# A change to a kernel

A Trainium2 kernel in raw Bass. Each change is traced through the code before it is run; then its result is given, and at the end why.

## The inputs

From the reference program:

~~~python
kernel_name = 'mk_conv_seq_d2_conv_nchw1024_d26d3c'
~~~

The reference program's inputs, by name, type and shape:

~~~text
x: float32 [2, 1024, 64, 64]
L0_conv_w1: float32 [256, 1024, 1, 1]
L0_conv_g1: float32 [256]
L0_conv_b1: float32 [256]
L0_conv_m1: float32 [256]
L0_conv_v1: float32 [256]
L0_conv_w_off: float32 [18, 256, 3, 3]
L0_conv_b_off: float32 [18]
L0_conv_w2: float32 [256, 256, 3, 3]
L0_conv_g2: float32 [256]
L0_conv_b2: float32 [256]
L0_conv_m2: float32 [256]
L0_conv_v2: float32 [256]
L0_conv_w3: float32 [1024, 256, 1, 1]
L0_conv_g3: float32 [1024]
L0_conv_b3: float32 [1024]
L0_conv_m3: float32 [1024]
L0_conv_v3: float32 [1024]
L1_conv_Wt: float32 [512, 1024]
L1_conv_Wp: float32 [512, 1024]
L1_conv_Wg: float32 [512, 1024]
L1_conv_Wz: float32 [1024, 512]
L1_conv_gn_w: float32 [1024]
L1_conv_gn_b: float32 [1024]
~~~

## The kernel

This version passes the check below. Parts that the changes do not touch are left out, as marked.

~~~python
import concourse.bass as bass
from concourse import mybir
import math
fp32 = mybir.dt.float32
f32r = mybir.dt.float32r
i32 = mybir.dt.int32
ALU = mybir.AluOpType
ACT = mybir.ActivationFunctionType
AX = mybir.AxisListType
IMGS, CIN, CMID, SIDE, CP = 2, 1024, 256, 64, 512
PIX = SIDE * SIDE
NPX = 512
CHUNKS = PIX // NPX
ALLC = IMGS * CHUNKS
ROWS = NPX // SIDE
TILES = NPX // 128
KIN, KMID, KCP = CIN // 128, CMID // 128, CP // 128
TAPS = 9
NOFF = 2 * TAPS
HEAD, FOOT = 128, 192
OFFM = 2 * 3 * NOFF
EPS = 1e-5
VC = TAPS * CMID
VGROUPS = [(j * 512, min(VC, j * 512 + 512)) for j in range(5)]
HALF = PIX // 256
WIDE = (TAPS, TAPS)
GAMMA = 0.0001
ALPHA2 = [(math.sqrt((2.0 * GAMMA) ** o / math.factorial(o) * math.exp(-2.0 * GAMMA))) ** 2 for o in range(3)]
PAIRS = IMGS * PIX // 256
UNITS = PAIRS * TAPS
PADS = sum((7 if w else 0) + (3 if w < TAPS else 0) for w in WIDE)
GD = 3
GROUPS = 3 * KCP
XR = 3
ZRING = 71
ZT = KIN * CHUNKS
ORDER = (0, 5, 1, 6, 2, 7, 3, 8, 4)
def tap(u):
    return ORDER[u % TAPS]
def gathers(u):
    return 1 if tap(u) < WIDE[u // TAPS // (PAIRS // IMGS)] else 2
WIDER_FROM = 66
def slot_of(u, i):
    if i and u < WIDER_FROM:
        return u % GD
    return (u - WIDER_FROM if i else u) % (GD + 1)
def slot_user(u, i):
    return max((v for v in range(max(u - 2 * GD, 0), u) if slot_of(v, i) == slot_of(u, i)), default=None)
def gather_count(u, i):
    return sum(gathers(v) for v in range(u + 1) if slot_of(v, i) == slot_of(u, i))
ALONE = 5
def shared(p):
    return p >= ALONE
def prod_count(u):
    return u + 1 - ALONE * TAPS
def corner(u, c):
    return 2 + (c if gathers(u) == 1 else (0, 2, 1, 3)[c])
def f_points():
    ends, n = [], 0
    for s in range(ALLC + 2):
        for point in range(7):
            if s == 9 and point > 2 or 10 <= s <= 16 and point not in (0, 4) or s == 17 and point < 6:
                n += 1
            ends.append(n)
    return ends
def p_points(start):
    ends, n = [], start
    for c in range(ALLC):
        first = n
        for q in range(GROUPS):
            n = min(UNITS, first + 2 * TAPS * (q + 1) // GROUPS)
            ends.append(n)
    return ends
F_ENDS = f_points()
P_ENDS = p_points(F_ENDS[-1])
ENDS = F_ENDS + P_ENDS
def sums_due(k):
    return [p for p in range(PAIRS) for e in [next(i for i, n in enumerate(ENDS) if n >= TAPS * p + TAPS)] if e + 2 == k]
TAB_OPS = 22
FIN_LAG = 4
def at_least(eng, sem, value):
    if value > 0:
        eng.wait_ge(sem, value)
def product(nc, out, wh, wl, xh, xl, first, last):
    nc.tensor.matmul(out, wh, xh, start=first, stop=False)
    nc.tensor.matmul(out, wh, xl, start=False, stop=False)
    return nc.tensor.matmul(out, wl, xh, start=False, stop=last)
class Memory:
    def __init__(self, nc):
        self.nc = nc
        self.at = 8320
    def put(self, name, shape, dt=fp32, at=None):
        size = 4
        for n in shape[1:]:
            size *= n
        if at is None:
            at = self.at
            self.at += (size + 31) // 32 * 32
        return self.nc.alloc_sbuf_tensor_at(name, shape, dt, offset=at)
    def region(self, size):
        at = self.at
        self.at += size
        return at
def program(nc, d):
    m = Memory(nc)
    KB = 1024
    G_AT = m.region(24 * KB)
    G = [[m.put(f"g{i}_{j}", [128, 4, CMID], at=G_AT + 4 * KB * (2 * j + i)) for j in range(GD)] for i in range(2)]
    A_AT = m.region(8 * KB)
    A = m.put("a", [128, 4, CMID], at=A_AT)
    G[0].append(m.put("g0_3", [128, 4, CMID], at=A_AT + 4 * KB))
    AO_AT = m.region(2 * KB)
    AO = m.put("ao", [128, 2, CMID], at=AO_AT)
    TBL = [m.put(f"tbl{i}", [128, 2, TAPS, 6]) for i in range(3)]
    IDENT = m.put("ident", [128, 128])
    ONES = m.put("ones", [128, 128])
# ... lines 117 to 119 left out
    EPSC = m.put("eps", [128, 1])
    GSUM = [m.put(f"gsum{i}", [128, CHUNKS * KCP]) for i in range(IMGS)]
    SUMS = [m.put(f"sums{i}", [128, 2, KCP]) for i in range(IMGS)]
    TOT, COEF = [m.put(f"tot{i}", [128, 3]) for i in range(IMGS)], [m.put(f"coef{i}", [128, 3]) for i in range(IMGS)]
    GN = m.put("gn", [128, 2, KIN])
    FA, FB = [m.put(f"fa{i}", [128, KIN]) for i in range(IMGS)], [m.put(f"fb{i}", [128, KIN]) for i in range(IMGS)]
    FIN = [m.put(f"fin{i}", [128, 6]) for i in range(IMGS)]
    R1 = m.region(16 * KB)
    W1H, W1L = (m.put(n, [128, KIN * CMID], f32r, at=R1 + i * 8 * KB) for i, n in enumerate(("w1h", "w1l")))
    R2 = m.region(36 * KB)
    XIN = [m.put(f"xin{i}", [128, 2, NPX], at=R2 + 4 * KB * i) for i in range(XR)]
    XH = [m.put(f"xh{i}", [128, 2, NPX], f32r, at=R2 + 4 * KB * (XR + i)) for i in range(XR)]
    XL = [m.put(f"xl{i}", [128, 2, NPX], f32r, at=R2 + 4 * KB * (2 * XR + i)) for i in range(XR)]
    R3 = m.region(54 * KB)
    W2H, W2L = (m.put(n, [128, KMID, VC], f32r, at=R3 + i * 18 * KB) for i, n in enumerate(("w2h", "w2l")))
    VB = [m.put(f"vb{i}", [128, TAPS, CMID], at=R3 + 36 * KB + 9 * KB * i) for i in range(2)]
    R5 = m.region(30 * KB)
    O1H = [m.put(f"o1h{i}", [128, KMID, ROWS + 2, SIDE], f32r, at=R5 + 5 * KB * i) for i in range(3)]
    O1L = [m.put(f"o1l{i}", [128, KMID, ROWS + 2, SIDE], f32r, at=R5 + 5 * KB * (3 + i)) for i in range(3)]
    O1F = m.put("o1f", [128, KMID, NPX])
    Y = [m.put(f"y{i}", [OFFM, ROWS, SIDE]) for i in range(3)]
    WO = m.put("wo", [128, 6, 54])
    WOA, WOB = m.put("woa", [128, 6, OFFM], f32r), m.put("wob", [128, 6, OFFM], f32r)
    SEL = m.put("sel", [OFFM, 3, NOFF])
    BASE = m.put("base", [128, 2 * HALF, NOFF])
    BOFF = m.put("boff", [128, HALF, NOFF])
    BASEI = m.put("basei", [128, IMGS, HALF, TAPS])
    OFFS = m.put("offs", [128, HALF, NOFF])
    POS, FLF, GTT = (m.put(n, [128, HALF, NOFF]) for n in ("pos", "flf", "gtt"))
    FLI = m.put("fli", [128, HALF, NOFF], i32)
    TAB = m.put("tab", [128, HALF, TAPS, 6])
    W1R = m.put("w1r", [128, KIN * CMID], at=G_AT)
    W2R = m.put("w2r", [128, KMID, VC], at=G_AT + 8 * KB)
    W3H, W3L = (m.put(n, [128, KMID, CIN], f32r, at=R1 + i * 8 * KB) for i, n in enumerate(("w3h", "w3l")))
    XF = m.put("xf", [128, KIN, NPX], at=R2)
    wl_at = [R2 + 16 * KB, R2 + 24 * KB] + [R3 + 8 * KB * i for i in range(6)] + [R5 + 40 * KB, R5 + 48 * KB, None, R5 + 60 * KB + 128]
    WLH = [m.put(f"wlh{i}", [128, KIN, 128], f32r, at=R2 + 32 * KB if at is None else at) for i, at in enumerate(wl_at)]
    WLL = [m.put(f"wll{i}", [128, KIN, 128], f32r, at=R5 + 56 * KB if at is None else at + 4 * KB) for i, at in enumerate(wl_at)]
    TS = m.put("ts", [128, NPX], at=R3 + 48 * KB)
    GS = m.put("gs", [128, NPX], at=R3 + 50 * KB)
    ACL = m.put("acl", [128, 2, CMID], at=R3 + 52 * KB)
    X1H, X1L = (m.put(n, [128, KIN, NPX], f32r, at=R5 + 16 * KB * i) for i, n in enumerate(("x1h", "x1l")))
    O2H, O2L = (m.put(n, [128, KMID, NPX], f32r, at=R5 + 32 * KB + 4 * KB * i) for i, n in enumerate(("o2h", "o2l")))
    STAGE_AT = [R5 + 68 * KB + 128, R5 + 60 * KB + 128, R5 + 64 * KB + 128]
    STAGE = [m.put(f"stage{i}", [128, 1024], at=at) for i, at in enumerate(STAGE_AT)]
    G[1].append(m.put("g1_3", [128, 4, CMID], at=STAGE_AT[0]))
    WZH, WZL = m.put("wzh", [128, KIN, KCP, 128], f32r, at=R1), m.put("wzl", [128, KIN, KCP, 128], f32r, at=G_AT)
    XB = [m.put(f"xb{i}", [128, 2, NPX], at=G_AT + 16 * KB + 4 * KB * i) for i in range(2)]
    TB = m.put("tb", [128, KCP, NPX], at=A_AT)
    YH, YL = (m.put(n, [128, KCP, NPX], f32r, at=R2 + 8 * KB * i) for i, n in enumerate(("yh", "yl")))
    UB = [m.put(f"ub{i}", [128, NPX], at=R5 + 32 * KB + 2 * KB * i) for i in range(2)]
    z_at = [at + 2 * KB * i for g in range(GROUPS) for at in (wl_at[g] or R2 + 32 * KB, wl_at[g] + 4 * KB if wl_at[g] else R5 + 56 * KB) for i in range(2)]
    z_at += [R5 + 2 * KB * i for i in range(16)] + [R5 + 36 * KB, R5 + 38 * KB, R3 + 48 * KB, R3 + 50 * KB, R3 + 52 * KB, AO_AT, STAGE_AT[0]]
    Z = [m.put(f"z{i}", [128, NPX], at=at) for i, at in enumerate(z_at)]
    ZST = m.put("zst", [128, CHUNKS * KIN, 6], at=STAGE_AT[0] + 2 * KB)
    XT = XB + [m.put(f"xt{i}", [128, 2, NPX], at=at + 4 * KB * (i % 4)) for i, at in enumerate([R1] * 4 + [G_AT] * 4 + [R2] * 4)]
    BANK = [nc.alloc_psum_tensor(f"bank{i}", [128, NPX], fp32) for i in range(8)]
    ACC, OB = BANK[0:2], [BANK[i] for i in (0, 1, 5, 6)]
    RING = [BANK[i] for i in (2, 3, 4, 7)]
    YP, OP = BANK[5], BANK[6]
    TR = BANK[5:7]
    ZB = [BANK[i] for i in (2, 3, 4, 7, 5, 6)]
    PT, PM = BANK[0], BANK[1]
    used = []
    def sem(name):
        used.append(nc.alloc_semaphore(name))
        return used[-1]
    def sems(name, n):
        return [sem(f"{name}{i}") for i in range(n)]
    w1_in, w2_in = sems("w1_in", 4), sems("w2_in", KMID)
    wo_in, bn_in, tabc_in, cst_in = (sem(n) for n in ("wo_in", "bn_in", "tabc_in", "cst_in"))
# ... lines 191 to 198 left out
    tab_chain, tab_done, tab_out = sem("tab_chain"), sem("tab_done"), sem("tab_out")
    tbl_in, g_in, g_used = sems("tbl_in", 3), [sems(f"g{i}_in", GD + 1) for i in range(2)], sems("g_used", 2)
    prod_done, a_done, half_done, fold_done, ao_out = sem("prod_done"), sems("a_done", 2), sem("half_done"), sem("fold_done"), sem("ao_out")
    st_in, wh_done, wl_done = sems("st_in", 3), sem("wh_done"), sem("wl_done")
    acl_in, tr_done, o2_done, o2h_done, o2l_done = sem("acl_in"), sem("tr_done"), sem("o2_done"), sem("o2h_done"), sem("o2l_done")
    xf_in, w3_done, xr_done, x1_done, x1_out = sems("xf_in", 2), sem("w3_done"), sem("xr_done"), sem("x1_done"), sems("x1_out", 2)
    x1h_done, x1l_done, k_done, mm_done = sem("x1h_done"), sem("x1l_done"), sem("k_done"), sem("mm_done")
    gs_done, pg_done, ppg_done, ts_done, t_out = sem("gs_done"), sem("pg_done"), sem("ppg_done"), sem("ts_done"), sem("t_out")
    sums_set, tot_done, totp_done, coef_done = sem("sums_set"), sem("tot_done"), sem("totp_done"), sem("coef_done")
    t_in, u_done, u2_done, yh_done, yl_done = sem("t_in"), sem("u_done"), sem("u2_done"), sem("yh_done"), sem("yl_done")
    z_done, z_ev, y_used, stat_done, ag_done = sem("z_done"), sem("z_ev"), sem("y_used"), sem("stat_done"), sem("ag_done")
    dev_done = sem("dev_done")
    mu_done, var_done, fin_chain, fstd_done, fin_ready = sem("mu_done"), sem("var_done"), sem("fin_chain"), sem("fstd_done"), sem("fin_ready")
    xb_in, sum_done, o_done, out_done = sems("xb_in", len(XT)), sem("sum_done"), sem("o_done"), sems("out_done", 8)
    x_v = d["x"].rearrange("i (k p) n -> i p k n", p=128)
    out_v = d["out"].rearrange("i (k p) n -> i p k n", p=128)
    def stores(img):
        return 2 if WIDE[img] in (0, TAPS) and WIDE[img] else 3 if WIDE[img] else 1
    def vb_count(tiles, b):
        return 16 * sum(stores(i // (CHUNKS * TILES)) for i in range(b, tiles, 2))
    def halo_h_count(s):
        return 2 * sum(1 for i in range(s + 1) if i % CHUNKS)
    def halo_l_count(s):
        return 2 * (s + 1) + 2 * sum(1 for i in range(s + 1) if i % CHUNKS == CHUNKS - 1)
    def stage_count(w):
        return sum(1 for i in range(w + 1) if stage_slot(i) == stage_slot(w))
    def stage_slot(w):
        return w % 3 if w < 2 + GROUPS - 1 else 0
    def stage_user(w):
        return max((i for i in range(w) if stage_slot(i) == stage_slot(w)), default=None)
    def x1_slot(j):
        return j % 2 if j < ZT // 2 else (j - ZT // 2) % len(XT)
    def x1_before(j):
        return max((i + 1 for i in range(j) if x1_slot(i) == x1_slot(j)), default=0)
    def x1_count(j):
        return sum(1 for i in range(j + 1) if x1_slot(i) == x1_slot(j))
    def weight_view(w, w3, wl, wz):
        if w < 2:
            return w3[:, w, :]
        if w < 2 + GROUPS:
            return wl[w - 2][:].rearrange("p k c -> p (k c)")
        at = 2 * (w - 2 - GROUPS)
        return wz[:, at:at + 2].rearrange("p m k c -> p (m k c)")
    def weight_high(w):
        return weight_view(w, W3H, WLH, WZH)
    def weight_low(w):
        return weight_view(w, W3L, WLL, WZL)
    with nc.Block() as block:
        @block.sync
        def _(sp):
            def load_x(i):
                s, q = divmod(i, 4)
                at_least(sp, xl_done, i - XR + 1)
                sp.dma_start(XIN[i % XR][:], x_v[s // CHUNKS][:, 2 * q:2 * q + 2, s % CHUNKS * NPX:(s % CHUNKS + 1) * NPX]).then_inc(x_in[i % XR], 16)
            def store_v(s, t):
                tile = TILES * s + t
                img, b = s // CHUNKS, tile % 2
                px = (s % CHUNKS) * NPX + 128 * t
                w = WIDE[img]
                sp.wait_ge(v_ev, 5 * (tile + 1))
# ... lines 259 to 267 left out
            def stage(w):
                if stage_user(w) is not None:
                    sp.wait_ge(wl_done, stage_user(w) + 1)
                src = d["w3"][:, w * CIN:(w + 1) * CIN] if w < 2 else d["wl1"][:, (w - 2) * 1024:(w - 1) * 1024] if w < 2 + GROUPS else \
                    d["wz"][:, (w - 2 - GROUPS) * 1024:(w - 1 - GROUPS) * 1024]
                sp.dma_start(STAGE[stage_slot(w)][:], src).then_inc(st_in[stage_slot(w)], 16)
# ... lines 274 to 301 left out
            def table(i):
                img, h = divmod(i, 2)
                sp.wait_ge(tab_done, i + 1)
                sp.dma_start(d["tbl"][img][:, HALF * h:HALF * h + HALF], TAB[:]).then_inc(tab_out, 16)
            for i in range(XR, 2 * XR):
                load_x(i)
            for s in range(ALLC + 1):
# ... lines 309 to 319 left out
                if s:
                    for t in range(TILES):
                        store_v(s - 1, t)
                        if t == 0 and 4 * s + 2 * XR + 3 < 4 * ALLC:
# ... lines 324 to 328 left out
            def load_xf(n, h):
                if n == 0:
                    sp.wait_ge(x_used, 4 * ALLC)
                else:
                    sp.wait_ge(x1l_done, KIN * (n - 1) + 4 * h + 4)
                    sp.wait_ge(x1_out[h], 16 * n)
                src = x_v[n // CHUNKS][:, 4 * h:4 * h + 4, n % CHUNKS * NPX:(n % CHUNKS + 1) * NPX]
                sp.dma_start(XF[:, 4 * h:4 * h + 4, :], src).then_inc(xf_in[h], 16)
            def load_acl(p):
                if p == 0:
                    for b in range(2):
                        sp.wait_ge(vb_out[b], vb_count(TILES * ALLC, b))
                sp.wait_ge(ao_out, 16 * (p + 1))
                at_least(sp, tr_done, 2 * p)
                sp.dma_start(ACL[:], d["acc"][p]).then_inc(acl_in, 16)
            for h in range(2):
                load_xf(0, h)
            load_acl(0)
            for w in range(7, 9):
                stage(w)
            load_acl(1)
            for w in range(9, 12):
                stage(w)
            def load_t(zc):
                sp.wait_ge(t_out, 16 * KCP * (zc + 1))
                at_least(sp, yl_done, KCP * zc)
                sp.dma_start(TB[:], d["t"][zc]).then_inc(t_in, 16)
            for c in range(ALLC):
                n = c + 1
                if c == 0:
                    stage(12)
                if n < ALLC:
                    load_acl(2 * n)
                    for h in range(2):
                        load_xf(n, h)
                    load_acl(2 * n + 1)
                else:
                    sp.wait_ge(fold_done, PAIRS)
                    sp.wait_ge(ao_out, 16 * PAIRS)
                    sp.wait_ge(tr_done, TILES * ALLC)
                    load_t(0)
                    for w in range(2 + GROUPS, 6 + GROUPS):
                        stage(w)
                if c == 0:
                    table(3)
                    stage(13)
            def load_x1(j):
                slot = x1_slot(j)
                at_least(sp, sum_done, 2 * x1_before(j))
                sp.dma_start(XT[slot][:], d["x1"][j // 4][:, 2 * (j % 4):2 * (j % 4) + 2, :]).then_inc(xb_in[slot], 16)
            def store_out(i):
                n, k = i // KIN % CHUNKS, i % KIN
                sp.wait_ge(o_done, i + 1)
                at_least(sp, out_done[i % 8], 16 * (i // 8))
                sp.dma_start(out_v[i // (KIN * CHUNKS)][:, k, n * NPX:(n + 1) * NPX], Z[i % ZRING][:]).then_inc(out_done[i % 8], 16)
            for zc in range(1, CHUNKS + 1):
                load_t(zc)
            for h in range(2):
                sp.wait_ge(x1_out[h], 16 * ALLC)
            for j in range(2):
                load_x1(j)
            load_t(CHUNKS + 1)
            for i in range(ZT):
                store_out(i)
                if i % 2 and i // 2 + 2 < ZT // 2 + 2:
                    load_x1(i // 2 + 2)
                if i % KIN == 3 and CHUNKS + 2 + i // KIN < ALLC:
                    load_t(CHUNKS + 2 + i // KIN)
            sp.wait_ge(z_done, IMGS * ZT)
            for j in range(ZT // 2 + 2, ZT // 2 + len(XT)):
                load_x1(j)
            for i in range(ZT, IMGS * ZT):
                store_out(i)
                j = i // 2 + len(XT)
                if i % 2 and j < ZT:
                    load_x1(j)
            for b in range(8):
                sp.wait_ge(out_done[b], 16 * IMGS * ZT // 8)
        @block.gpsimd
        def _(pool):
            nc.gpsimd.memset(AO[:], 0.0).then_inc(pad_set, 1)
            def load_tbl(p):
                img, k = divmod(p, PAIRS // IMGS)
                pool.wait_ge(tab_out, 16 * (2 * img + k // (HALF // 2) + 1))
                at_least(pool, fold_done, p - 2)
                pool.dma_start(TBL[p % 3][:], d["tbl"][img][:, 2 * k:2 * k + 2]).then_inc(tbl_in[p % 3], 16)
            for u in range(UNITS):
                p, t = divmod(u, TAPS)
                img = p // (PAIRS // IMGS)
                if u == 0:
                    for b in range(2):
                        pool.wait_ge(vb_out[b], vb_count(TILES * CHUNKS, b))
                    pool.wait_ge(pad_out, 16 * PADS)
                    load_tbl(0)
                    load_tbl(1)
                if p == PAIRS // IMGS and t == 0:
                    for b in range(2):
                        pool.wait_ge(vb_out[b], vb_count(TILES * ALLC, b))
                if t == 0:
                    pool.wait_ge(tbl_in[p % 3], 16 * (p // 3 + 1))
                for i in (1, 0):
                    g, slot = g_in[i][slot_of(u, i)], G[i][slot_of(u, i)]
                    if u == WIDER_FROM + GD:
                        pool.wait_ge(wl_done, 2 + GROUPS)
                    if slot_user(u, i) is not None:
                        pool.wait_ge(g_used[i], slot_user(u, i) + 1)
                    at = TBL[p % 3][:].bitcast(i32)
                    if gathers(u) == 1:
                        pool.indirect_dma_start(slot[:].rearrange("p a c -> p (a c)"), None, d["vwide"][img],
                                                bass.IndirectOffsetOnAxis(ap=at[:, i, tap(u), 0:1], axis=0)).then_inc(g, 16)
                    else:
                        for y in range(2):
                            pool.indirect_dma_start(slot[:, 2 * y:2 * y + 2, :].rearrange("p a c -> p (a c)"), None, d["vone"][img],
                                                    bass.IndirectOffsetOnAxis(ap=at[:, i, tap(u), y:y + 1], axis=0)).then_inc(g, 16)
                if t == 4 and p + 2 < PAIRS:
                    load_tbl(p + 2)
        @block.scalar
        def _(act):
            def gather(u):
                p, t = divmod(u, TAPS)
                if t == 0:
                    act.wait_ge(tbl_in[p % 3], 16 * (p // 3 + 1))
                slot = G[1][slot_of(u, 1)]
                act.wait_ge(g_in[1][slot_of(u, 1)], 16 * gather_count(u, 1))
                for c in range(4):
                    w = corner(u, c)
                    ins = nc.scalar.activation(slot[:, c, :], slot[:, c, :], ACT.Copy, scale=TBL[p % 3][:, 1, tap(u), w:w + 1])
                ins.then_inc(prod_done, 1)
            def store_sums(k):
                for p in sums_due(k):
                    act.wait_ge(fold_done, p + 1)
                    act.dma_start(d["acc"][p], AO[:]).then_inc(ao_out, 16)
            def split_high(w):
                act.wait_ge(st_in[stage_slot(w)], 16 * stage_count(w))
                if w == 0:
                    act.wait_ge(x_used, 4 * ALLC)
                if w == 4:
                    act.wait_ge(v_done, 5 * TILES * ALLC)
                if w == 8:
                    for b in range(2):
                        act.wait_ge(vb_out[b], vb_count(TILES * ALLC, b))
                if w == 10:
                    act.wait_ge(op_done, ALLC)
# ... lines 472 to 477 left out
            def x_high(i):
                act.wait_ge(x_in[i % XR], 16 * (i // XR + 1))
                at_least(act, x_used, i - XR + 1)
                nc.scalar.activation(XH[i % XR][:], XIN[i % XR][:], ACT.Copy).then_inc(xh_done, 1)
            def o1(s):
# ... lines 483 to 497 left out
            def v_evict(s, t):
                tile = TILES * s + t
                at_least(act, vb_out[tile % 2], vb_count(tile, tile % 2))
                for j, (lo, hi) in enumerate(VGROUPS):
                    act.wait_ge(v_done, 5 * tile + j + 1)
                    nc.scalar.activation(VB[tile % 2][:].rearrange("p t c -> p (t c)")[:, lo:hi], RING[(5 * tile + j) % 4][:, 0:hi - lo], ACT.Copy).then_inc(v_ev, 1)
# ... lines 504 to 556 left out
            def o2(n):
                act.wait_ge(tr_done, TILES * (n + 1))
                for k in range(KMID):
                    nc.scalar.activation(TR[k][:], TR[k][:], ACT.Relu, bias=BI2[:, k:k + 1], scale=SC2[:, k:k + 1]).then_inc(o2_done, 1)
                if n == 0:
                    act.wait_ge(op_done, ALLC)
                at_least(act, w3_done, KIN * n)
                for k in range(KMID):
                    act.wait_ge(o2_done, KMID * n + k + 1)
                    nc.scalar.activation(O2H[:, k, :], TR[k][:], ACT.Copy).then_inc(o2h_done, 1)
            def x1(n, k):
                act.wait_ge(xr_done, KIN * n + k + 1)
                nc.scalar.activation(XF[:, k, :], XF[:, k, :], ACT.Relu, bias=BI3[:, k:k + 1]).then_inc(x1_done, 1)
            def x1_high(n, k):
                if n and k < KIN - 1:
                    act.wait_ge(k_done, (KIN - 1) * (n - 1) + k + 1)
                elif n:
                    act.wait_ge(mm_done, GROUPS * n)
                act.wait_ge(x1_done, KIN * n + k + 1)
                nc.scalar.activation(X1H[:, k, :], XF[:, k, :], ACT.Copy).then_inc(x1h_done, 1)
            def g_evict(j):
                act.wait_ge(mm_done, 3 * j + 1)
                at_least(act, ppg_done, j)
                if j == 0:
                    for b in range(2):
                        act.wait_ge(vb_out[b], vb_count(TILES * ALLC, b))
                n = j % (CHUNKS * KCP)
                nc.scalar.activation(GS[:], RING[3 * j % 4][:], ACT.Copy, accum_out=GSUM[j // (CHUNKS * KCP)][:, n:n + 1]).then_inc(gs_done, 1)
            def t_evict(j):
                act.wait_ge(mm_done, 3 * j + 3)
                at_least(act, t_out, 16 * j)
                nc.scalar.activation(TS[:], RING[(3 * j + 2) % 4][:], ACT.Copy).then_inc(ts_done, 1)
            def store_t(j):
                act.wait_ge(ts_done, j + 1)
                act.dma_start(d["t"][j // KCP][:, j % KCP, :], TS[:]).then_inc(t_out, 16)
            def store_x1(n, h):
                act.wait_ge(x1_done, KIN * n + 4 * h + 4)
                act.dma_start(d["x1"][n][:, 4 * h:4 * h + 4, :], XF[:, 4 * h:4 * h + 4, :]).then_inc(x1_out[h], 16)
            def p_gather(c, q, first):
                i = GROUPS * c + q
                at = P_ENDS[i - 1] if i else F_ENDS[-1]
                for u in range(at, min(at + 1, P_ENDS[i])) if first else range(at + 1, P_ENDS[i]):
                    if shared(u // TAPS):
                        gather(u)
            def y_scale(zc, k):
                img = zc // CHUNKS
                act.wait_ge(t_in, 16 * (zc + 1))
                act.wait_ge(coef_done, img + 1)
                at_least(act, u2_done, KCP * zc + k - 1)
                nc.scalar.activation(UB[k % 2][:], TB[:, k, :], ACT.Identity, bias=COEF[img][:, 1:2], scale=COEF[img][:, 2:3]).then_inc(u_done, 1)
            def y_high(zc, k):
                act.wait_ge(u2_done, KCP * zc + k + 1)
                if zc == 0 and k == 0:
                    for h in range(2):
                        act.wait_ge(x1_out[h], 16 * ALLC)
                    act.wait_ge(x1l_done, KIN * ALLC)
                if zc and k < KCP - 1:
                    act.wait_ge(y_used, (KCP - 1) * (zc - 1) + k + 1)
                elif zc:
                    act.wait_ge(z_done, KIN * zc)
                nc.scalar.activation(YH[:, k, :], TB[:, k, :], ACT.Identity, bias=COEF[zc // CHUNKS][:, 0:1]).then_inc(yh_done, 1)
            o2(0)
            for k in range(KIN):
# ... lines 620 to 626 left out
            for c in range(ALLC):
                n = c + 1
                for q in range(10):
# ... lines 630 to 648 left out
                    if n == ALLC and q == 4:
                        for k in range(KCP):
                            y_scale(0, k)
                        for k in range(KCP):
                            y_high(0, k)
# ... lines 654 to 660 left out
                for q in (10, 11):
                    if n < ALLC:
                        for k in range(4 * (q - 10), 4 * (q - 10) + 4):
                            x1_high(n, k)
                    store_sums(len(F_ENDS) + GROUPS * c + q)
                    p_gather(c, q, True)
                    p_gather(c, q, False)
            t_evict(KCP * ALLC - 1)
            store_t(KCP * ALLC - 1)
            def z_evict(i):
                act.wait_ge(z_done, i + 1)
                if i == 3 * KIN * KCP // 2:
                    act.wait_ge(t_out, 16 * KCP * ALLC)
                if i >= ZRING:
                    act.wait_ge(out_done[(i - ZRING) % 8], 16 * ((i - ZRING) // 8 + 1))
                nc.scalar.activation(Z[i % ZRING][:], ZB[i % 6][:], ACT.Copy).then_inc(z_ev, 1)
            def fin_std(img):
                act.wait_ge(var_done, img + 1)
                nc.scalar.activation(FIN[img][:, 4:5], PM[:, 2 * img + 1:2 * img + 2], ACT.Sqrt, scale=1.0 / 128, bias=EPSC[:]).then_inc(fstd_done, 1)
            def fin(i):
                act.wait_ge(sum_done, i + 1)
                nc.scalar.activation(Z[i % ZRING][:], Z[i % ZRING][:], ACT.Identity, bias=FB[i // ZT][:, i % KIN:i % KIN + 1]).then_inc(o_done, 1)
            for i in range(IMGS * ZT):
                zc, k = divmod(i, KIN)
                if zc + 1 < ALLC and k == KIN - 2:
                    for kk in range(KCP):
                        y_high(zc + 1, kk)
                z_evict(i)
                if zc + 1 < ALLC and k < KCP:
                    y_scale(zc + 1, k)
                if i == ZT + FIN_LAG - 1:
                    fin_std(0)
                if i >= ZT + FIN_LAG:
                    fin(i - ZT - FIN_LAG)
            for i in range(ZT - FIN_LAG, ZT):
                fin(i)
            fin_std(1)
            for i in range(ZT, IMGS * ZT):
                fin(i)
        @block.vector
        def _(v):
            def add_products(u, t, p, h):
                slot = G[1][slot_of(u, 1)][:].rearrange("p a c -> p (a c)")
                acc = A[:, 2:4, :].rearrange("p a c -> p (a c)")
                steps = (TAPS - 1) * (p - ALONE) + t
                if t == 0 and h == 1:
                    return
                if h == 0:
                    v.wait_ge(prod_done, prod_count(u))
                if t == 0:
                    at_least(v, fold_done, p)
                    nc.vector.tensor_tensor(acc, slot[:, 0:2 * CMID], slot[:, 2 * CMID:4 * CMID], ALU.add).then_inc(g_used[1], 1)
                elif h == 0:
                    v.wait_ge(g_used[1], u)
                    nc.vector.tensor_tensor(acc, acc, slot[:, 0:2 * CMID], ALU.add).then_inc(half_done, 1)
                else:
                    v.wait_ge(half_done, steps)
                    nc.vector.tensor_tensor(acc, acc, slot[:, 2 * CMID:4 * CMID], ALU.add).then_inc(g_used[1], 1)
            def corner_sum(u, i, c, t, p):
                slot, w = G[i][slot_of(u, i)], corner(u, c)
# ... lines 721 to 723 left out
                if t == 0 and c < 2:
                    at_least(v, fold_done, p)
                    nc.vector.tensor_scalar(acc, slot[:, c, :], scale, None, ALU.mult).then_inc(a_done[i], 1)
                    return
                if c == 1:
                    v.wait_ge(g_used[i], u)
                else:
                    at_least(v, a_done[i], 3 * u + (0, None, 1, 2)[c])
                ins = nc.vector.scalar_tensor_tensor(out=acc, in0=slot[:, c, :], scalar=scale, in1=acc, op0=ALU.mult, op1=ALU.add)
                if c < 3:
                    ins.then_inc(a_done[i], 1)
                else:
                    ins.then_inc(g_used[i], 1)
            def gather(u):
                p, t = divmod(u, TAPS)
                if t == 0:
                    v.wait_ge(tbl_in[p % 3], 16 * (p // 3 + 1))
                if shared(p):
                    for c in range(3):
                        corner_sum(u, 0, c, t, p)
                    add_products(u, t, p, 0)
                    corner_sum(u, 0, 3, t, p)
                    add_products(u, t, p, 1)
                else:
                    for c in range(4):
                        for i in range(2):
                            corner_sum(u, i, c, t, p)
                if t == TAPS - 1:
                    fold(p, u)
            def fold(p, u):
                if p == 0:
                    v.wait_ge(pad_out, 16 * PADS)
                at_least(v, ao_out, 16 * p)
                v.wait_ge(a_done[0], 3 * u + 3)
                v.wait_ge(g_used[0], u + 1)
                nc.vector.tensor_tensor(AO[:, 0, :], A[:, 0, :], A[:, 1, :], ALU.add)
                v.wait_ge(g_used[1], u + 1)
                if not shared(p):
                    v.wait_ge(a_done[1], 3 * u + 3)
                nc.vector.tensor_tensor(AO[:, 1, :], A[:, 2, :], A[:, 3, :], ALU.add).then_inc(fold_done, 1)
            def f_gather(s, point):
                i = 7 * s + point
                for u in range(F_ENDS[i - 1] if i else 0, F_ENDS[i]):
                    gather(u)
            def p_gather(c, q, first):
                i = GROUPS * c + q
                at = P_ENDS[i - 1] if i else F_ENDS[-1]
                for u in range(at, min(at + 1, P_ENDS[i])) if first else range(at + 1, P_ENDS[i]):
                    gather(u)
            def split_low(w):
                v.wait_ge(wh_done, w + 1)
                nc.vector.tensor_tensor(weight_low(w), STAGE[stage_slot(w)][:], weight_high(w).bitcast(fp32), ALU.subtract).then_inc(wl_done, 1)
            def x_low(i):
                v.wait_ge(xh_done, i + 1)
                nc.vector.tensor_tensor(XL[i % XR][:], XIN[i % XR][:], XH[i % XR][:].bitcast(fp32), ALU.subtract).then_inc(xl_done, 1)
# ... lines 779 to 798 left out
                def link(ins):
                    nonlocal count
                    count += 1
                    ins.then_inc(tab_chain, 1)
                    v.wait_ge(tab_chain, count)
# ... lines 804 to 850 left out
            for i, (sc, bi, bn) in enumerate(((SC1, BI1, BN1), (SC2, BI2, BN2), (SC3, BI3, BN3))):
                v.wait_ge(bn_chain, 4 + i if i == 0 else 6)
                nc.vector.tensor_tensor(bi[:], sc[:], bn[:, 2, :], ALU.mult).then_inc(bi_step, 1)
            for i, (bi, bn) in enumerate(((BI1, BN1), (BI2, BN2), (BI3, BN3))):
                v.wait_ge(bi_step, i + 1)
                nc.vector.tensor_tensor(bi[:], bn[:, 1, :], bi[:], ALU.subtract).then_inc(bn_chain, 1)
            for s in range(ALLC + 2):
# ... lines 858 to 882 left out
                if s >= 2:
                    at = (s - 2) % 4 * TILES
                    v.wait_ge(op_done, s - 1)
                    nc.vector.tensor_copy(OFFS[:, at:at + TILES, :], OP[:, 0:TILES * NOFF].rearrange("p (t o) -> p t o", o=NOFF)).then_inc(off_done, 1)
                f_gather(s, 5)
                if s % 4 == 1 and 5 <= s < ALLC:
# ... lines 889 to 892 left out
            def o2_low(n):
                for k in range(KMID):
                    v.wait_ge(o2h_done, KMID * n + k + 1)
                    nc.vector.tensor_tensor(O2L[:, k, :], TR[k][:], O2H[:, k, :].bitcast(fp32), ALU.subtract).then_inc(o2l_done, 1)
            def residual(n, k):
                v.wait_ge(w3_done, KIN * n + k + 1)
                v.wait_ge(xf_in[k // 4], 16 * (n + 1))
                nc.vector.scalar_tensor_tensor(out=XF[:, k, :], in0=OB[k % 4][:], scalar=SC3[:, k:k + 1], in1=XF[:, k, :],
                                               op0=ALU.mult, op1=ALU.add).then_inc(xr_done, 1)
            def x1_low(n, k):
                v.wait_ge(x1h_done, KIN * n + k + 1)
                nc.vector.tensor_tensor(X1L[:, k, :], XF[:, k, :], X1H[:, k, :].bitcast(fp32), ALU.subtract).then_inc(x1l_done, 1)
            def taylor(j):
                img, o = j // (CHUNKS * KCP), j % KCP
                p = RING[(3 * j + 1) % 4]
                v.wait_ge(gs_done, j + 1)
                v.wait_ge(mm_done, 3 * j + 2)
                at_least(v, ppg_done, j)
                nc.vector.tensor_tensor_reduce(out=GS[:], in0=p[:], in1=GS[:], scale=1.0, scalar=SUMS[img][:, 0, o:o + 1], op0=ALU.mult,
                                               op1=ALU.add, accum_out=SUMS[img][:, 0, o:o + 1]).then_inc(pg_done, 1)
                v.wait_ge(pg_done, j + 1)
                nc.vector.tensor_tensor_reduce(out=GS[:], in0=p[:], in1=GS[:], scale=1.0, scalar=SUMS[img][:, 1, o:o + 1], op0=ALU.mult,
                                               op1=ALU.add, accum_out=SUMS[img][:, 1, o:o + 1]).then_inc(ppg_done, 1)
            def totals(img):
                v.wait_ge(gs_done, CHUNKS * KCP * (img + 1))
                v.wait_ge(ppg_done, CHUNKS * KCP * (img + 1))
                nc.vector.reduce_sum(TOT[img][:, 0:1], GSUM[img][:], AX.X)
                nc.vector.reduce_sum(TOT[img][:, 1:3], SUMS[img][:], AX.X).then_inc(tot_done, 1)
            def coefficients(img):
                v.wait_ge(totp_done, img + 1)
                for i in range(3):
                    ins = nc.vector.tensor_scalar(COEF[img][:, i:i + 1], PT[:, 3 * img + i:3 * img + i + 1], ALPHA2[i], None, ALU.mult)
                ins.then_inc(coef_done, 1)
            def y_square(zc, k):
                v.wait_ge(u_done, KCP * zc + k + 1)
                nc.vector.tensor_tensor(TB[:, k, :], UB[k % 2][:], TB[:, k, :], ALU.mult).then_inc(u2_done, 1)
            def y_low(zc, k):
                v.wait_ge(yh_done, KCP * zc + k + 1)
                nc.vector.scalar_tensor_tensor(out=YL[:, k, :], in0=TB[:, k, :], scalar=COEF[zc // CHUNKS][:, 0:1], in1=YH[:, k, :].bitcast(fp32),
                                               op0=ALU.add, op1=ALU.subtract).then_inc(yl_done, 1)
            v.wait_ge(sums_set, IMGS)
            o2_low(0)
# ... lines 935 to 976 left out
            def stats(i):
                v.wait_ge(z_ev, i + 1)
                nc.vector.bn_stats(ZST[:, i % ZT, :], Z[i % ZRING][:]).then_inc(stat_done, 1)
            def fin_mean(img):
                f = FIN[img]
                v.wait_ge(stat_done, ZT * (img + 1))
                nc.vector.bn_aggr(f[:, 0:2], ZST[:]).then_inc(ag_done, 1)
                v.wait_ge(mu_done, img + 1)
                nc.vector.tensor_scalar(f[:, 2:3], PM[:, 2 * img:2 * img + 1], 1.0 / 128, None, ALU.mult).then_inc(fin_chain, 1)
                v.wait_ge(fin_chain, 6 * img + 1)
                nc.vector.tensor_tensor(f[:, 3:4], f[:, 0:1], f[:, 2:3], ALU.subtract).then_inc(fin_chain, 1)
                v.wait_ge(fin_chain, 6 * img + 2)
                nc.vector.tensor_tensor(f[:, 3:4], f[:, 3:4], f[:, 3:4], ALU.mult).then_inc(fin_chain, 1)
                v.wait_ge(fin_chain, 6 * img + 3)
                nc.vector.tensor_tensor(f[:, 3:4], f[:, 3:4], f[:, 1:2], ALU.add).then_inc(dev_done, 1)
            def fin_scale(img):
                f = FIN[img]
                v.wait_ge(fstd_done, img + 1)
                nc.vector.reciprocal(f[:, 5:6], f[:, 4:5]).then_inc(fin_chain, 1)
                v.wait_ge(fin_chain, 6 * img + 4)
                nc.vector.tensor_scalar(FA[img][:], GN[:, 0, :], f[:, 5:6], None, ALU.mult).then_inc(fin_chain, 1)
                v.wait_ge(fin_chain, 6 * img + 5)
                nc.vector.tensor_scalar(FB[img][:], FA[img][:], f[:, 2:3], None, ALU.mult).then_inc(fin_chain, 1)
                v.wait_ge(fin_chain, 6 * img + 6)
                nc.vector.tensor_tensor(FB[img][:], GN[:, 1, :], FB[img][:], ALU.subtract).then_inc(fin_ready, 1)
                v.wait_ge(fin_ready, img + 1)
            def add_x1(i):
                j, k = i // 2, i % KIN
                v.wait_ge(xb_in[x1_slot(j)], 16 * x1_count(j))
                nc.vector.scalar_tensor_tensor(out=Z[i % ZRING][:], in0=Z[i % ZRING][:], scalar=FA[i // ZT][:, k:k + 1], in1=XT[x1_slot(j)][:, i % 2, :],
                                               op0=ALU.mult, op1=ALU.add).then_inc(sum_done, 1)
            v.wait_ge(cst_in, 48)
            for i in range(IMGS * ZT):
                zc, k = divmod(i, KIN)
                if zc + 1 < ALLC and k == KIN - 2:
                    for kk in range(KCP):
                        y_low(zc + 1, kk)
                if i == 2:
                    coefficients(1)
                if i == ZT:
                    fin_mean(0)
                stats(i)
                if zc + 1 < ALLC and k < KCP:
                    y_square(zc + 1, k)
                if i == ZT + FIN_LAG - 1:
                    fin_scale(0)
                if i >= ZT + FIN_LAG:
                    add_x1(i - ZT - FIN_LAG)
            for i in range(ZT - FIN_LAG, ZT):
                add_x1(i)
            fin_mean(1)
            fin_scale(1)
            for i in range(ZT, IMGS * ZT):
                add_x1(i)
        @block.tensor
        def _(pe):
            def conv1(s, q):
                i = 4 * s + q
                if s == 0:
                    pe.wait_ge(w1l_done, q + 1)
                elif q == 0:
                    pe.wait_ge(o1_done, KMID * s)
                pe.wait_ge(xl_done, i + 1)
                for kk in range(2):
                    k = 2 * q + kk
                    for c in range(KMID):
                        at = k * CMID + 128 * c
                        last = product(nc, ACC[c][:], W1H[:, at:at + 128], W1L[:, at:at + 128], XH[i % XR][:, kk, :], XL[i % XR][:, kk, :], k == 0, k == KIN - 1)
                last.then_inc(x_used, 1)
            def taps(s, t):
                tile, r = TILES * s + t, s % 3
                if tile == 0:
                    pe.wait_ge(w2l_done, KMID)
                if t == 0:
                    pe.wait_ge(o1l_done, KMID * (s + 1))
                px = (1 + 2 * t) * SIDE
                for j, (lo, hi) in enumerate(VGROUPS):
                    count = 5 * tile + j
                    at_least(pe, v_ev, count - 3)
                    for k in range(KMID):
                        oh, ol = (o[r][:, k].rearrange("p r c -> p (r c)")[:, px:px + 128] for o in (O1H, O1L))
# ... lines 1058 to 1062 left out
            def offsets(s):
                r, after = s % 3, s + 1 if s % CHUNKS < CHUNKS - 1 else s
                if s == 0:
                    pe.wait_ge(wol_done, 1)
                at_least(pe, halo_h, halo_h_count(after))
                pe.wait_ge(halo_l, halo_l_count(after))
                at_least(pe, y_done, s)
# ... lines 1070 to 1075 left out
            def select(s):
                pe.wait_ge(ys_done, s + 1)
                at_least(pe, off_done, s)
                for t in range(TILES):
                    for dx in range(3):
                        last = nc.tensor.matmul(OP[:, t * NOFF:(t + 1) * NOFF], Y[dx][:].rearrange("p r c -> p (r c)")[:, 128 * t:128 * t + 128],
                                                SEL[:, dx, :], start=dx == 0, stop=dx == 2)
                last.then_inc(op_done, 1)
# ... lines 1084 to 1098 left out
            def transposes(n, i):
                if n == 0 and i == 0:
                    pe.wait_ge(cst_in, 48)
                    pe.wait_ge(off_done, ALLC)
                if i == 0:
                    at_least(pe, xr_done, KIN * n)
                if i % 2 == 0:
                    pe.wait_ge(acl_in, 16 * (2 * n + i // 2 + 1))
                for k in range(KMID):
                    last = nc.tensor.transpose(TR[k][:, 128 * i:128 * i + 128], ACL[:, i % 2, 128 * k:128 * k + 128], IDENT[:])
                last.then_inc(tr_done, 1)
            def expand(n, o):
                if n == 0 and o == 0:
                    pe.wait_ge(wl_done, 2)
                    pe.wait_ge(o1_done, KMID * ALLC)
                if o == 0:
                    pe.wait_ge(o2l_done, KMID * (n + 1))
                if n == CHUNKS + 1 and o == 0:
                    pe.wait_ge(coef_done, 1)
                at_least(pe, xr_done, KIN * n + o - 3)
                for k in range(KMID):
                    last = product(nc, OB[o % 4][:], W3H[:, k, 128 * o:128 * o + 128], W3L[:, k, 128 * o:128 * o + 128], O2H[:, k, :], O2L[:, k, :], k == 0, k == KMID - 1)
                last.then_inc(w3_done, 1)
            def ring_free(j):
                if j >= 4:
                    pe.wait_ge((gs_done, ppg_done, ts_done)[(j - 4) % 3], (j - 4) // 3 + 1)
            def project(c, q, k):
                wh, wl = WLH[q][:, k, :], WLL[q][:, k, :]
                return product(nc, RING[(GROUPS * c + q) % 4][:], wh, wl, X1H[:, k, :], X1L[:, k, :], k == 0, k == KIN - 1)
            def sum_over_partitions(img):
                pe.wait_ge(tot_done, img + 1)
                nc.tensor.matmul(PT[:, 3 * img:3 * img + 3], ONES[:], TOT[img][:], start=True, stop=True).then_inc(totp_done, 1)
# ... lines 1131 to 1165 left out
            def z_product(i, k):
                o = i % KIN
                return product(nc, ZB[i % 6][:], WZH[:, o, k, :], WZL[:, o, k, :], YH[:, k, :], YL[:, k, :], k == 0, k == KCP - 1)
            def z_pair(zc, i):
                for t in (i, i + 1):
                    at_least(pe, z_ev, t - 5)
                for k in range(KCP):
                    pe.wait_ge(yl_done, KCP * zc + k + 1)
                    a, b = z_product(i, k), z_product(i + 1, k)
                    if i % KIN and k < KCP - 1:
                        b.then_inc(y_used, 1)
                a.then_inc(z_done, 1)
                b.then_inc(z_done, 1)
            def partition_mean(img):
                pe.wait_ge(ag_done, img + 1)
                nc.tensor.matmul(PM[:, 2 * img:2 * img + 1], ONES[:], FIN[img][:, 0:1], start=True, stop=True).then_inc(mu_done, 1)
            def partition_var(img):
                pe.wait_ge(dev_done, img + 1)
                nc.tensor.matmul(PM[:, 2 * img + 1:2 * img + 2], ONES[:], FIN[img][:, 3:4], start=True, stop=True).then_inc(var_done, 1)
# ... lines 1185 to 1210 left out
def build(nc, d):
    def dram(name, shape):
        return nc.dram_tensor(name, shape, fp32, kind="Internal").ap()
    d["vwide"] = [dram(f"vwide{i}", [HEAD + w * PIX + FOOT, 2 * CMID]) if w else None for i, w in enumerate(WIDE)]
    d["vone"] = [dram(f"vone{i}", [HEAD + (TAPS - w) * PIX + FOOT, CMID]) if w < TAPS else None for i, w in enumerate(WIDE)]
    d["tbl"] = [dram(f"tbl_d{i}", [128, 2 * HALF, TAPS, 6]) for i in range(IMGS)]
    d["acc"] = [dram(f"acc{p}", [128, 2, CMID]) for p in range(PAIRS)]
    d["x1"] = [dram(f"x1_{n}", [128, KIN, NPX]) for n in range(ALLC)]
    d["t"] = [dram(f"t{n}", [128, KCP, NPX]) for n in range(ALLC)]
    program(nc, d)
def kernel(**inputs):
# ... lines 1222 to 1226 left out
    F = np.float32
    def per_part(a):
        return np.ascontiguousarray(a.reshape(-1, 128, a.shape[-1]).transpose(1, 0, 2))
    def chan(*vs):
        return np.ascontiguousarray(np.stack([v.reshape(-1, 128).T for v in vs], 1))
# ... lines 1232 to 1255 left out
    d = {k: nc.dram_tensor("in_" + k, v.shape, mybir.dt.from_np(v.dtype), kind="ExternalInput").ap() for k, v in arrays.items()}
    d["out"] = nc.dram_tensor("out", (IMGS, CIN, PIX), fp32, kind="ExternalOutput").ap()
# ... lines 1258 to 1261 left out
~~~

## The check

Each version is built for the chip and then run in the instruction-level simulator with its race detector on. The run must end, and the outputs must be finite and agree with the reference within bounds. A version can fail by a data race, a semaphore race, a deadlock, NaN or inf, wrong values, a read of memory that it has not written, or a refusal by the build. The simulator fills memory that was never written with NaN and refuses most reads of bytes that still belong to an earlier tile.

## Change 1, to the kernel above

~~~diff
--- before.py
+++ after.py
@@ -32,7 +32,7 @@
 GD = 3
 GROUPS = 3 * KCP
 XR = 3
-ZRING = 71
+ZRING = 69
 ZT = KIN * CHUNKS
 ORDER = (0, 5, 1, 6, 2, 7, 3, 8, 4)
 def tap(u):
@@ -77,7 +77,8 @@
 def sums_due(k):
     return [p for p in range(PAIRS) for e in [next(i for i, n in enumerate(ENDS) if n >= TAPS * p + TAPS)] if e + 2 == k]
 TAB_OPS = 22
-FIN_LAG = 4
+def adds_by(x):
+    return max(0, min(64, 3 * (x - 3) // 2, x + 4))
 def at_least(eng, sem, value):
     if value > 0:
         eng.wait_ge(sem, value)
@@ -164,12 +165,12 @@
     STAGE = [m.put(f"stage{i}", [128, 1024], at=at) for i, at in enumerate(STAGE_AT)]
     G[1].append(m.put("g1_3", [128, 4, CMID], at=STAGE_AT[0]))
     WZH, WZL = m.put("wzh", [128, KIN, KCP, 128], f32r, at=R1), m.put("wzl", [128, KIN, KCP, 128], f32r, at=G_AT)
-    XB = [m.put(f"xb{i}", [128, 2, NPX], at=G_AT + 16 * KB + 4 * KB * i) for i in range(2)]
+    XB = [m.put(f"xb{i}", [128, 2, NPX], at=at) for i, at in enumerate((G_AT + 16 * KB, G_AT + 20 * KB, R3 + 48 * KB))]
     TB = m.put("tb", [128, KCP, NPX], at=A_AT)
     YH, YL = (m.put(n, [128, KCP, NPX], f32r, at=R2 + 8 * KB * i) for i, n in enumerate(("yh", "yl")))
     UB = [m.put(f"ub{i}", [128, NPX], at=R5 + 32 * KB + 2 * KB * i) for i in range(2)]
     z_at = [at + 2 * KB * i for g in range(GROUPS) for at in (wl_at[g] or R2 + 32 * KB, wl_at[g] + 4 * KB if wl_at[g] else R5 + 56 * KB) for i in range(2)]
-    z_at += [R5 + 2 * KB * i for i in range(16)] + [R5 + 36 * KB, R5 + 38 * KB, R3 + 48 * KB, R3 + 50 * KB, R3 + 52 * KB, AO_AT, STAGE_AT[0]]
+    z_at += [R5 + 2 * KB * i for i in range(16)] + [R5 + 36 * KB, R5 + 38 * KB, R3 + 52 * KB, AO_AT, STAGE_AT[0]]
     Z = [m.put(f"z{i}", [128, NPX], at=at) for i, at in enumerate(z_at)]
     ZST = m.put("zst", [128, CHUNKS * KIN, 6], at=STAGE_AT[0] + 2 * KB)
     XT = XB + [m.put(f"xt{i}", [128, 2, NPX], at=at + 4 * KB * (i % 4)) for i, at in enumerate([R1] * 4 + [G_AT] * 4 + [R2] * 4)]
@@ -227,7 +228,7 @@
     def stage_user(w):
         return max((i for i in range(w) if stage_slot(i) == stage_slot(w)), default=None)
     def x1_slot(j):
-        return j % 2 if j < ZT // 2 else (j - ZT // 2) % len(XT)
+        return j % len(XB) if j < ZT // 2 else (j - ZT // 2) % len(XT)
     def x1_before(j):
         return max((i + 1 for i in range(j) if x1_slot(i) == x1_slot(j)), default=0)
     def x1_count(j):
@@ -349,10 +350,6 @@
             load_acl(1)
             for w in range(9, 12):
                 stage(w)
-            def load_t(zc):
-                sp.wait_ge(t_out, 16 * KCP * (zc + 1))
-                at_least(sp, yl_done, KCP * zc)
-                sp.dma_start(TB[:], d["t"][zc]).then_inc(t_in, 16)
             for c in range(ALLC):
                 n = c + 1
                 if c == 0:
@@ -363,10 +360,6 @@
                         load_xf(n, h)
                     load_acl(2 * n + 1)
                 else:
-                    sp.wait_ge(fold_done, PAIRS)
-                    sp.wait_ge(ao_out, 16 * PAIRS)
-                    sp.wait_ge(tr_done, TILES * ALLC)
-                    load_t(0)
                     for w in range(2 + GROUPS, 6 + GROUPS):
                         stage(w)
                 if c == 0:
@@ -381,21 +374,19 @@
                 sp.wait_ge(o_done, i + 1)
                 at_least(sp, out_done[i % 8], 16 * (i // 8))
                 sp.dma_start(out_v[i // (KIN * CHUNKS)][:, k, n * NPX:(n + 1) * NPX], Z[i % ZRING][:]).then_inc(out_done[i % 8], 16)
-            for zc in range(1, CHUNKS + 1):
-                load_t(zc)
             for h in range(2):
                 sp.wait_ge(x1_out[h], 16 * ALLC)
-            for j in range(2):
+            sp.wait_ge(ts_done, KCP * ALLC)
+            sp.wait_ge(t_out, 16 * KCP * ALLC)
+            sp.wait_ge(ppg_done, KCP * ALLC)
+            for j in range(len(XB)):
                 load_x1(j)
-            load_t(CHUNKS + 1)
             for i in range(ZT):
                 store_out(i)
-                if i % 2 and i // 2 + 2 < ZT // 2 + 2:
-                    load_x1(i // 2 + 2)
-                if i % KIN == 3 and CHUNKS + 2 + i // KIN < ALLC:
-                    load_t(CHUNKS + 2 + i // KIN)
+                if i % 2:
+                    load_x1(i // 2 + len(XB))
             sp.wait_ge(z_done, IMGS * ZT)
-            for j in range(ZT // 2 + 2, ZT // 2 + len(XT)):
+            for j in range(ZT // 2 + len(XB), ZT // 2 + len(XT)):
                 load_x1(j)
             for i in range(ZT, IMGS * ZT):
                 store_out(i)
@@ -442,6 +433,12 @@
                                                     bass.IndirectOffsetOnAxis(ap=at[:, i, tap(u), y:y + 1], axis=0)).then_inc(g, 16)
                 if t == 4 and p + 2 < PAIRS:
                     load_tbl(p + 2)
+            pool.wait_ge(fold_done, PAIRS)
+            pool.wait_ge(g_used[0], UNITS)
+            for zc in range(ALLC):
+                pool.wait_ge(t_out, 16 * KCP * (zc + 1))
+                at_least(pool, yl_done, KCP * zc)
+                pool.dma_start(TB[:], d["t"][zc]).then_inc(t_in, 16)
         @block.scalar
         def _(act):
             def gather(u):
@@ -686,14 +683,12 @@
                     for kk in range(KCP):
                         y_high(zc + 1, kk)
                 z_evict(i)
-                if zc + 1 < ALLC and k < KCP:
-                    y_scale(zc + 1, k)
-                if i == ZT + FIN_LAG - 1:
+                if zc + 1 < ALLC and 2 <= k < 2 + KCP:
+                    y_scale(zc + 1, k - 2)
+                if i == ZT + 3:
                     fin_std(0)
-                if i >= ZT + FIN_LAG:
-                    fin(i - ZT - FIN_LAG)
-            for i in range(ZT - FIN_LAG, ZT):
-                fin(i)
+                for j in range(adds_by(i - ZT - 2), adds_by(i - ZT - 1)):
+                    fin(j)
             fin_std(1)
             for i in range(ZT, IMGS * ZT):
                 fin(i)
@@ -1015,15 +1010,13 @@
                     coefficients(1)
                 if i == ZT:
                     fin_mean(0)
+                for j in range(adds_by(i - ZT - 1), adds_by(i - ZT)):
+                    add_x1(j)
                 stats(i)
-                if zc + 1 < ALLC and k < KCP:
-                    y_square(zc + 1, k)
-                if i == ZT + FIN_LAG - 1:
+                if zc + 1 < ALLC and 2 <= k < 2 + KCP:
+                    y_square(zc + 1, k - 2)
+                if i == ZT + 3:
                     fin_scale(0)
-                if i >= ZT + FIN_LAG:
-                    add_x1(i - ZT - FIN_LAG)
-            for i in range(ZT - FIN_LAG, ZT):
-                add_x1(i)
             fin_mean(1)
             fin_scale(1)
             for i in range(ZT, IMGS * ZT):
~~~

### Trace

1. The diff, hunk by hunk.
- `ZRING` goes from 71 to 69, touching the modulus of `Z` and the `out_done` wait in `z_evict`.
- `FIN_LAG` is replaced by `adds_by(x)`, which paces `add_x1` on VectorE and `fin` on ScalarE.
- `XB` gains a third 4 KiB buffer at R3+48 KB. `z_at` drops R3+48 and R3+50 KB, and `XT` and `xb_in` become 15 long.
- `x1_slot` cycles over 3 slots for j < 32.
- `load_t` leaves the sync queue, with its waits on `fold_done`, `ao_out` and `tr_done`. The `TB` loads move to gpsimd behind `fold_done`, `g_used[0]`, `t_out` and `yl_done`.
- Sync waits on `ts_done`, `t_out` and `ppg_done` before `load_x1`, and its x1 loop bounds change.
- `y_scale` and `y_square` move to k = 2..5. `fin` and `add_x1` follow `adds_by`.

2. Constants: CHUNKS = 4096/512 = 8, ALLC = 16, KIN = 8, KCP = 4, ZT = 64, GROUPS = 12, PAIRS = 32, UNITS = 288. `z_at` has 12·4 = 48, plus 16, plus 5, which is 69 entries. That matches `ZRING`, so `Z[i % ZRING]` stays in bounds.

3. Does the third `XB` collide with a live tile? R3+48..52 KB holds `TS` and `GS`. `TS` is read last by the DMA counted in `t_out`, and `sp.wait_ge(t_out, 16 * KCP * ALLC)` waits for all 64·16 = 1024. `GS` is last used in the second reduce of `taylor(63)`, covered by `ppg_done` ≥ 64. `VB[1]` reaches R3+54 KB, and `g_evict(0)` already waited for its stores before `GS` was written. The buffer is free.

4. Do the removed sync waits leave stages or x1 loads unordered with the gather slots? `STAGE[0]` shares bytes with G[1][3], and `XB[0:2]` with G[0][2] and G[1][2]. In the c = 14 trip (n = 15) sync runs `load_acl(31)`, which waits `ao_out` ≥ 16·32 = 512. Each `ao_out` increment belongs to a store issued after `fold_done` ≥ p+1, so 512 implies `fold_done` = 32. `fold` itself waits for both `g_used`. The order survives.

5. `tr_done` = 64 protected `ACL` at R3+52 KB, now Z[66]. `o2(15)` on ScalarE waits `tr_done` ≥ 64 before any `z_evict` there. AO is Z[67]: PE waits `acl_in` ≥ 512, sent after `ao_out` 512, and ScalarE waits for PE's `tr_done`. Both are ordered through that chain.

6. `TB` on gpsimd covers `A` and G[0][3]. `pool.wait_ge(fold_done, PAIRS)` covers the last read of `A`, and `pool.wait_ge(g_used[0], UNITS)` covers the last read of G[0][3]. For a middle trip, zc = 5, the load waits `t_out` ≥ 384 and `yl_done` ≥ 20. `y_low(4, 3)` follows `y_high`, which follows `y_square` and `y_scale(4, ·)`, so `t_in` ≥ 80 was already met before the next increment. Only one load is in flight on `t_in`. The transfer is DRAM to SBUF in fp32, with no PSUM operand and no cast, so it is legal from gpsimd. Nothing follows it on that queue.

7. x1 loads: sync first issues j = 0, 1, 2. After `store_out(1)` comes j = 3, slot 0, waiting `sum_done` ≥ 2. At i = 57 comes j = 31, slot 1. At i = 59, 61, 63 come j = 32, 33, 34, in slots 0, 1, 2, waiting 62, 64 and 60. Then j = 35..46, then j = 47 at i = 65, up to j = 63 at i = 97. Every j is loaded once, and `x1_count` gives the matching semaphore value.

8. `y_scale` at k = 2..5: at zc = 0 it handles chunk 1 with parts 0..3, and `y_high(1, ·)` and `y_low(1, ·)` run at k = 6. `y_square` is moved by the same amount. `y_scale(1, 2)` waits `u2_done` ≥ 5, given by `y_square(1, 0)` at k = 2 on VectorE, which does not depend on that later scale. No cycle appears here.

9. `adds_by` by hand: x = 3 gives min(64, 0, 7) = 0; x = 4 gives 3//2 = 1; x = 5 gives 3; x = 6 gives 4; x = 18 gives 22; x = 19 gives 23; x = 60 and above gives 64. VectorE ends at x = 63, ScalarE at x = 62, both at 64. All 64 adds and fins are therefore listed, and the removed tail loops are not missed. The first add is at i = 68, after `fin_scale(0)` at i = 67, so `FA` is ready.

10. Does `fin` come early enough for the shorter ring? `z_evict(i)` contains
`if i >= ZRING: act.wait_ge(out_done[(i - ZRING) % 8], 16 * ((i - ZRING) // 8 + 1))`.
The first such trip is i = 69, waiting `out_done[0]` ≥ 16. That comes from `store_out(0)`, which waits `sp.wait_ge(o_done, i + 1)`, i.e. `o_done` ≥ 1. In the printed code `o_done` is incremented only in `fin`, on ScalarE.

11. Which fins has ScalarE issued before `z_evict(69)`? The fin loop runs `range(adds_by(i - ZT - 2), adds_by(i - ZT - 1))`, after `z_evict(i)` in the same trip.
- i = 67: `range(adds_by(1), adds_by(2))` = range(0, 0), and `fin_std(0)` is issued.
- i = 68: `range(adds_by(2), adds_by(3))` = range(0, 0), empty.
- i = 69: `z_evict(69)` comes first, then `range(adds_by(3), adds_by(4))` = range(0, 1), which holds `fin(0)`.
So `fin(0)` stands behind the wait that needs it. The Trainium skill's PSUM page gives ScalarE a strict FIFO queue, and the wait precedes `fin(0)` in ScalarE's own instruction stream, so it cannot be overtaken.

12. Could another increment meet `out_done[0]`? `store_out(8)`, which shares that semaphore, comes later on sync and needs `o_done` ≥ 9. Every printed increment of `out_done` is in `store_out`. With the earlier constants, `fin(0)` was issued at i = 68 and the first ring wait came at i = 71, with `fin(0)` already behind it. The new pacing starts one trip later and the ring wait two trips sooner.

13. The rest of the machine then stops. VectorE does `add_x1(0)` at i = 68 and waits in `stats(69)` for `z_ev` ≥ 70. PE stops once its `z_ev` waits exceed 69. Sync sits in `store_out(0)`.

14. Unprinted parts (`split_high`, the ends of the PE program) hold no visible bearing on this cycle. The buffer reuse in steps 3 to 7 closes, so nothing earlier is found to fail. The cycle ScalarE `z_evict(69)` → sync `store_out(0)` → ScalarE `fin(0)` holds on every schedule, so the forecast is a deadlock.

Verdict before the run: it deadlocks (chance of passing: 2 in 100).

### Result

The version deadlocked.

~~~text
DeadlockException: Deadlock detected!
simulate(): machine quiescent with 53 timeline(s) still parked — deadlock:
  core 0 I-15081: parked on SemWait { wait: SyncWait { sync_type: semaphore, id: 201, ant_name: Some("z_ev"), wait_mode: sem_ge_imm, wait_value: Some(70), wait_reg: None }, receive_overhead_ns: 7 }
  core 0 I-26188: parked on SemWait { wait: SyncWait { sync_type: semaphore, id: 199, ant_name: Some("yl_done"), wait_mode: sem_ge_imm, wait_value: Some(37), wait_reg: None }, receive_overhead_ns: 29 }
[cut]
~~~

## Trying a fix

Steps 10 and 11 found it. `z_ev` 70 is VectorE's `stats(69)`; `yl_done` 37 is PE opening chunk 9. Both follow from ScalarE stopping in `z_evict(69)`, with `fin(0)` behind it. The repair must issue `fin(i - ZRING)` before `z_evict(i)`, without preceding `fin_scale(0)`.

~~~diff
--- before.py
+++ after.py
@@ -683,4 +683,6 @@
                     for kk in range(KCP):
                         y_high(zc + 1, kk)
+                for j in range(adds_by(i - ZT - 2), adds_by(i - ZT - 1)):
+                    fin(j)
                 z_evict(i)
                 if zc + 1 < ALLC and 2 <= k < 2 + KCP:
@@ -688,6 +690,4 @@
                 if i == ZT + 3:
                     fin_std(0)
-                for j in range(adds_by(i - ZT - 2), adds_by(i - ZT - 1)):
-                    fin(j)
             fin_std(1)
             for i in range(ZT, IMGS * ZT):
~~~

Before `z_evict(i)` ScalarE has now issued `adds_by(i - 65)` fins, and i - 68 are needed: 1 for 1 at i = 69, 3 for 2 at i = 70, 4 for 3 at i = 71, and enough afterwards. Those fins need adds from VectorE's trip i - 1, before `stats(i - 1)`, so no new cycle appears. The x1 loads trail by about five fins, which also closes. A race in the reused buffers that the deadlock hid remains the risk. Chance of passing: 88 in 100.

The patched version passed the check.

The run confirms that issuing the fins before `z_evict(i)` cures the deadlock, and it shows no race in the reused buffers; the patched version was not run on a chip. All of change 1 stays but the place of the `fin` loop, though no hunk was tested alone. The patch adds an order: from i = 69, where a trip has fins, the eviction stands behind them, and so behind VectorE's adds.

## Why change 1 failed

A wait must not precede, in one engine's stream, the only work that can satisfy it. The rule comes from the code: `store_out` waits for `o_done`, and in the printed code only `fin` increments that. Before the change, 71 slots and `FIN_LAG = 4` put `fin(0)` at i = 68, three trips ahead of the first ring wait. By that order a chip would hang too (not run).

The trace in hindsight. The forecast was right, and step 11 decided it. Step 13 is false in "PE stops once its `z_ev` waits exceed 69". `z_pair(9, 72)` asks for `z_ev` ≥ 67 and 68, both met by 69, and TensorE stops at its next wait, on `yl_done`. The rest of step 13 holds. Step 14 sets aside the unprinted end of the PE program, and the result confirms that nothing stops the run earlier. The patched version keeps the third `XB`, the gpsimd `TB` loads and the shorter `z_at`, and does not put the removed sync waits back. Its pass supports steps 3 to 7, taken together.

To carry over. When a ring is shortened or the pacing of the work that frees its slots is changed, compare the first trip that waits for a reused slot with the trip that issues the freeing instruction, and check which comes first within one trip when both stand on the same engine.
